# A change to a kernel

A Trainium2 kernel in Tile for eight cores. Each change is traced through the code before it is run; then its result is given, and at the end why.

## The reference

~~~python
import numpy as np
import jax
import jax.numpy as jnp
def _softmax(x, axis=-1):
    return jax.nn.softmax(x, axis=axis)
def _gelu(x):
    return jax.nn.gelu(x, approximate=True)
def _silu(x):
    return jax.nn.silu(x)
def _sigmoid(x):
    return jax.nn.sigmoid(x)
def _layernorm(x, axis=-1, eps=1e-05):
    m = jnp.mean(x, axis=axis, keepdims=True)
    v = jnp.var(x, axis=axis, keepdims=True)
    return (x - m) / jnp.sqrt(v + eps)
def _scatter_add(tgt, idx, src, axis=0):
    return tgt.at[idx].add(src)
def _segment_sum(src, seg, n):
    return jax.ops.segment_sum(src, seg, n)
kernel_name = 'mk_seq_preln_d1_jaxref_r8_f909ba'
def setup_float32(seed: int=0):
    np.random.seed(seed)
    _w = jnp.asarray
    def _L0_attn_setup():
        import jax, jax.numpy as jnp
        import numpy as np
        D_MODEL = 128
        N_HEADS = 16
        D_K = D_MODEL // N_HEADS
        B, S = (4, 256)
        key = jax.random.key(0)
        ks = jax.random.split(key, 9)
        sc = 1.0 / np.sqrt(D_MODEL)
        return {'x': jax.random.normal(ks[0], (B, S, D_MODEL), dtype=jnp.float32), 'Wq': jax.random.normal(ks[1], (D_MODEL, D_MODEL), dtype=jnp.float32) * sc, 'bq': jax.random.normal(ks[2], (D_MODEL,), dtype=jnp.float32) * 0.02, 'Wk': jax.random.normal(ks[3], (D_MODEL, D_MODEL), dtype=jnp.float32) * sc, 'bk': jax.random.normal(ks[4], (D_MODEL,), dtype=jnp.float32) * 0.02, 'Wv': jax.random.normal(ks[5], (D_MODEL, D_MODEL), dtype=jnp.float32) * sc, 'bv': jax.random.normal(ks[6], (D_MODEL,), dtype=jnp.float32) * 0.02, 'Wo': jax.random.normal(ks[7], (D_MODEL, D_MODEL), dtype=jnp.float32) * sc, 'bo': jax.random.normal(ks[8], (D_MODEL,), dtype=jnp.float32) * 0.02}
    _L0_attn_in = _L0_attn_setup()
    def _L0_ffn_setup():
        import jax, jax.numpy as jnp
        import numpy as np
        B, S, D, F, E = (8, 128, 128, 512, 8)
        EPS = 1e-05
        key = jax.random.key(0)
        ks = jax.random.split(key, 4)
        s = 0.02
        return {'input_features': jax.random.normal(ks[0], (B, S, D), jnp.float32), 'centroids': jax.random.normal(ks[1], (E, D), jnp.float32) * 0.1, 'ln_g': jnp.ones((E, D), jnp.float32), 'ln_b': jnp.zeros((E, D), jnp.float32), 'w1': jax.random.normal(ks[2], (E, D, F), jnp.float32) * s, 'b1': jnp.zeros((E, F), jnp.float32), 'w2': jax.random.normal(ks[3], (E, F, D), jnp.float32) * s, 'b2': jnp.zeros((E, D), jnp.float32)}
    _L0_ffn_in = _L0_ffn_setup()
    _d = {'L0_attn_x': _L0_attn_in['x'], 'L0_attn_Wq': _L0_attn_in['Wq'], 'L0_attn_bq': _L0_attn_in['bq'], 'L0_attn_Wk': _L0_attn_in['Wk'], 'L0_attn_bk': _L0_attn_in['bk'], 'L0_attn_Wv': _L0_attn_in['Wv'], 'L0_attn_bv': _L0_attn_in['bv'], 'L0_attn_Wo': _L0_attn_in['Wo'], 'L0_attn_bo': _L0_attn_in['bo'], 'L0_ffn_centroids': _L0_ffn_in['centroids'], 'L0_ffn_ln_g': _L0_ffn_in['ln_g'], 'L0_ffn_ln_b': _L0_ffn_in['ln_b'], 'L0_ffn_w1': _L0_ffn_in['w1'], 'L0_ffn_b1': _L0_ffn_in['b1'], 'L0_ffn_w2': _L0_ffn_in['w2'], 'L0_ffn_b2': _L0_ffn_in['b2']}
    _x0 = _d['L0_attn_x']
    _d['L0_attn_x'] = jax.random.normal(jax.random.fold_in(jax.random.key(0), 1), (4, 1024, 128), dtype=_x0.dtype)
    del _x0
    return _d
def reference_float32(L0_attn_x, L0_attn_Wq, L0_attn_bq, L0_attn_Wk, L0_attn_bk, L0_attn_Wv, L0_attn_bv, L0_attn_Wo, L0_attn_bo, L0_ffn_centroids, L0_ffn_ln_g, L0_ffn_ln_b, L0_ffn_w1, L0_ffn_b1, L0_ffn_w2, L0_ffn_b2):
    def _L0_attn_ref(x, Wq, bq, Wk, bk, Wv, bv, Wo, bo):
        import jax, jax.numpy as jnp
        import numpy as np
        D_MODEL = 128
        N_HEADS = 16
        D_K = D_MODEL // N_HEADS
        B, S = (4, 256)
        b, s, _ = x.shape
        q = (x @ Wq + bq).reshape(b, s, N_HEADS, D_K).transpose(0, 2, 1, 3)
        k = (x @ Wk + bk).reshape(b, s, N_HEADS, D_K).transpose(0, 2, 1, 3)
        v = (x @ Wv + bv).reshape(b, s, N_HEADS, D_K).transpose(0, 2, 1, 3)
        scores = jnp.einsum('bhqd,bhkd->bhqk', q, k) / jnp.sqrt(jnp.float32(D_K))
        attn = jax.nn.softmax(scores, axis=-1)
        out = jnp.einsum('bhqk,bhkd->bhqd', attn, v)
        out = out.transpose(0, 2, 1, 3).reshape(b, s, D_MODEL)
        return out @ Wo + bo
    def _L0_ffn_ref(input_features, centroids, ln_g, ln_b, w1, b1, w2, b2):
        import jax, jax.numpy as jnp
        import numpy as np
        B, S, D, F, E = (8, 128, 128, 512, 8)
        EPS = 1e-05
        x = input_features.reshape(-1, D)
        aff = jax.lax.stop_gradient(x @ centroids.T)
        eid = jnp.argmax(aff, axis=-1)
        alpha = jax.nn.sigmoid(jnp.sum(x * centroids[eid], axis=-1, keepdims=True))
        mu = jnp.mean(x, axis=-1, keepdims=True)
        var = jnp.mean((x - mu) ** 2, axis=-1, keepdims=True)
        xn = (x - mu) * jax.lax.rsqrt(var + EPS)
        xln = xn * ln_g[eid] + ln_b[eid]
        onehot = jax.nn.one_hot(eid, E, dtype=x.dtype)
        ffn = jnp.zeros_like(x)
        for e in range(E):
            h = jax.nn.relu(xln @ w1[e] + b1[e])
            ffn = ffn + onehot[:, e:e + 1] * (h @ w2[e] + b2[e])
        out = x + alpha * ffn
        return out.reshape(input_features.shape)
    x = L0_attn_x
    x = x + _L0_attn_ref(_layernorm(x, axis=-1), L0_attn_Wq, L0_attn_bq, L0_attn_Wk, L0_attn_bk, L0_attn_Wv, L0_attn_bv, L0_attn_Wo, L0_attn_bo)
    x = x + _L0_ffn_ref(_layernorm(x, axis=-1), L0_ffn_centroids, L0_ffn_ln_g, L0_ffn_ln_b, L0_ffn_w1, L0_ffn_b1, L0_ffn_w2, L0_ffn_b2)
    return x
_drawn_inputs = setup_float32
def setup_float32(seed=0):
    import zlib
    import numpy as np
    out = dict(_drawn_inputs(seed))
    spreads = {'L0_ffn_ln_g': (1.0, 0.6),
     'L0_ffn_ln_b': (0.0, 2.0),
     'L0_ffn_b1': (0.0, 0.638),
     'L0_ffn_b2': (0.0, 0.1)}
    factors = {'L0_attn_bq': 21.886, 'L0_attn_bk': 64.0}
    for name, (base, spread) in spreads.items():
        noise = np.random.default_rng([zlib.crc32(name.encode()), seed]).standard_normal(out[name].shape)
        drawn = base * np.exp(spread * noise) if base else spread * noise
        out[name] = jnp.asarray(drawn.astype(out[name].dtype))
    for name, factor in factors.items():
        out[name] = (out[name] * factor).astype(out[name].dtype)
    return out
def setup_inputs():
    return {k: jnp.asarray(v).astype(jnp.bfloat16) for k, v in setup_float32(0).items()}
def reference(**inputs):
    out = reference_float32(**{k: v.astype(jnp.float32) for k, v in inputs.items()})
    return jax.tree.map(lambda v: v.astype(jnp.bfloat16), out)
~~~

## The kernel

This version passes the check below.

~~~python
import math
from concourse import mybir
import concourse.bass as bass
from concourse.masks import make_identity
F32 = mybir.dt.float32
BF = mybir.dt.bfloat16
AF = mybir.ActivationFunctionType
OP = mybir.AluOpType
ET = mybir.EngineType
EPS = 1e-5
NE = 8
ONES2 = 1.0019378662109375
def input_shard_spec():
    return {"L0_attn_x": (("core_a", "core_b"), None, None)}
def kernel(tc, ins, outs):
    nc = tc.nc
    out = outs[0]
    x_in = ins["L0_attn_x"]
    with (
        tc.sbuf_pool(name="cst", bufs=1) as cst,
        tc.sbuf_pool(name="pp", bufs=14) as pp,
        tc.sbuf_pool(name="wk", bufs=2) as wk,
        tc.psum_pool(name="sc", bufs=3) as scp,
        tc.psum_pool(name="ms", bufs=2) as msp,
    ):
        C = lambda shape, dt, name: cst.tile(shape, dt, name=name)
        xt = C([128, 2, 2, 2, 128], BF, "xt")
        xtf = xt[:].rearrange("p a h i d -> p (a h i) d")
        xq = C([128, 2, 2, 128], BF, "xq")
        wraw = {n: C([128, 128], BF, "raw" + n) for n in ("Wq", "Wk", "Wv")}
        brow = C([1, 2, 16, 32], BF, "brow")
        bvb = C([128, 16, 8], BF, "bvb")
        wqp = C([128, 16, 32], BF, "wqp")
        wkp = C([128, 16, 32], BF, "wkp")
        epst = C([128, 1], F32, "epst")
        mhalf = C([128, 4], F32, "mhalf")
        one1 = C([1, 128], BF, "one1")
        ident = C([128, 128], BF, "ident")
        vaug = C([128, 8, 16, 32], BF, "vaug")
        wop = C([128, 4, 128], BF, "wop")
        gbc = C([128, 128], BF, "gbc")
        b1r = C([8, 512], BF, "b1r")
        w1 = C([128, NE, 512], BF, "w1")
        w2 = C([128, 4, NE, 128], BF, "w2")
        b2bc = C([128, NE, 128], BF, "b2bc")
        iota8 = C([128, 8], F32, "iota8")
        identf = C([128, 128], F32, "identf")
        ident3 = C([128, 128], BF, "ident3")
        lastr = C([128, 1], F32, "lastr")
        selc = C([8, 8, 128], BF, "selc")
        mln = C([128, NE, 128], BF, "mln")
        w1p = C([128, NE, 512], BF, "w1p")
        gT = C([128, 72], F32, "gT")
        gTb = C([128, 8], BF, "gTb")
        xT = C([128, 1024], BF, "xT")
        QT = C([128, 4, 512], BF, "QT")
        KT = C([128, 4, 1024], BF, "KT")
        bcol = C([128, 8], F32, "bcol")
        xnb = [C([128, 128], BF, f"xnb{i}") for i in range(2)]
        xbt = C([128, 128], BF, "xbt")
        st = C([128, 8, 6], F32, "st")
        mv = C([128, 8, 2], F32, "mv")
        rstd = C([128, 8], F32, "rstd")
        nmr = C([128, 8], F32, "nmr")
        xh = C([128, 8, 128], BF, "xh")
        with tc.manual_schedule():
            half_pe = nc.tensor.partition_id() % 2
            half_pool = nc.gpsimd.partition_id() % 2
            xv = x_in[0].rearrange("(h p a i) d -> a p h (i d)", h=2, a=2, i=2)
            for a in range(2):
                nc.sync.dma_start(out=xt[:, a].rearrange("p h i d -> p h (i d)"), in_=xv[a])
            for n in ("Wk", "Wq"):
                nc.scalar.dma_start(out=wraw[n][:], in_=ins["L0_attn_" + n][:, :])
            nc.scalar.preload_act_table_set("natural_log_exp_and_others")
            nc.gpsimd.memset(brow[:], 0.0)
            nc.gpsimd.memset(brow[:, 1, :, 8:9], 1.0)
            nc.sync.dma_start(out=brow[:, 1, :, 0:8], in_=ins["L0_attn_bk"][:].rearrange("(o h d) -> o h d", o=1, d=8))
            nc.sync.dma_start(out=brow[:, 0, :, 0:8], in_=ins["L0_attn_bq"][:].rearrange("(o h d) -> o h d", o=1, d=8))
            nc.sync.dma_start(out=wraw["Wv"][:], in_=ins["L0_attn_Wv"][:, :])
            nc.sync.dma_start(out=bvb[:].rearrange("p h d -> p (h d)"), in_=ins["L0_attn_bv"][:].partition_broadcast(128))
            make_identity(nc, ident[:])
            nc.gpsimd.memset(one1[:], 1.0)
            nc.gpsimd.memset(gbc[:], 0.0)
            nc.sync.dma_start(out=gbc[0:8, :], in_=ins["L0_ffn_ln_g"][:, :])
            nc.sync.dma_start(out=gbc[32:40, :], in_=ins["L0_ffn_ln_b"][:, :])
            nc.sync.dma_start(out=gbc[64:72, :], in_=ins["L0_ffn_centroids"][:, :])
            nc.sync.dma_start(out=b1r[:], in_=ins["L0_ffn_b1"][:, :])
            for e in range(0, NE, 2):
                nc.sync.dma_start(out=w1[:, e:e + 2, :], in_=ins["L0_ffn_w1"][e:e + 2, :, :].rearrange("e d f -> d e f"))
            nc.gpsimd.memset(wop[:], 0.0)
            for j in range(4):
                nc.sync.dma_start(
                    out=wop[32 * j:32 * j + 8, :, :],
                    in_=ins["L0_attn_Wo"][:, :].rearrange("(g j d) m -> j d g m", g=4, j=4)[j],
                )
            nc.sync.dma_start(out=wop[8:9, 0, :], in_=ins["L0_attn_bo"][:].rearrange("(o m) -> o m", o=1))
            nc.sync.dma_start(out=b2bc[:].rearrange("p e m -> p (e m)"), in_=ins["L0_ffn_b2"][:, :].rearrange("e m -> (e m)").partition_broadcast(128))
            for f in range(4):
                nc.sync.dma_start(out=w2[:, f], in_=ins["L0_ffn_w2"][:, f * 128:(f + 1) * 128, :].rearrange("e f m -> f e m"))
            nc.gpsimd.memset(vaug[:].bitcast(F32), ONES2)
            nc.gpsimd.memset(mhalf[:], -0.5)
            nc.gpsimd.tensor_copy(lastr[:], ident[:, 127:128])
            nc.gpsimd.tensor_scalar(ident3[:], ident[:], lastr[:], None, op0=OP.subtract)
            nc.gpsimd.memset(ident3[:, 127:128], 0.0)
            nc.gpsimd.memset(selc[:].bitcast(F32), 0.0)
            nc.gpsimd.tensor_copy(selc[:, :, 127:128].rearrange("k e o -> k (e o)"), ident[0:8, 0:8])
            nc.gpsimd.tensor_copy(identf[:], ident[:])
            nc.gpsimd.iota(iota8[:], pattern=[[1, 8]], base=0, channel_multiplier=0, allow_small_or_imprecise_dtypes=True)
            for i in range(2):
                nc.gpsimd.memset(xnb[i][:, 127:128], 1.0)
            nc.gpsimd.tensor_copy(xq[:], xt[:, :, bass.ds(half_pool, 1), :, :].rearrange("p a h i d -> p a (h i) d"))
            nc.vector.memset(epst[:], EPS)
            nc.vector.memset(wkp[:].bitcast(F32), 0.0)
            nc.vector.memset(wqp[:].bitcast(F32), 0.0)
            nc.vector.memset(xbt[:], 1.0)
            def prep_w(dst, n):
                nc.vector.tensor_copy(dst[:, :, 0:8], wraw[n][:].rearrange("p (h d) -> p h d", d=8))
            def stats(i):
                nc.vector.bn_stats(st[:, i, :], xtf[:, i, :])
            def aggr(i):
                nc.vector.bn_aggr(mv[:, i, :], st[:, i, :])
            def norm(i):
                nc.vector.tensor_scalar(xh[:, i, :], xtf[:, i, :], mv[:, i, 0:1], rstd[:, i:i + 1], op0=OP.subtract, op1=OP.mult)
            bp = msp.tile([128, 8], F32, tag="m", name="bp")
            for i in range(8):
                nc.tensor.matmul(bp[:, i:i + 1], brow[:].rearrange("o a h d -> o (a h d)")[:, i * 128:(i + 1) * 128], one1[:, 0:1], start=(i == 0), stop=True, skip_group_check=True)
            prep_w(wkp, "Wk")
            stats(0)
            stats(1)
            aggr(0)
            stats(2)
            aggr(1)
            stats(3)
            aggr(2)
            aggr(3)
            nc.scalar.activation(rstd[:, 0:4], mv[:, 0:4, 1], AF.Ln, bias=epst[:])
            nc.scalar.activation(rstd[:, 0:4], rstd[:, 0:4], AF.Exp, scale=-0.5)
            prep_w(wqp, "Wq")
            nc.vector.tensor_copy(bcol[:], bp[:])
            nc.vector.scalar_tensor_tensor(nmr[:, 2:4], mv[:, 2:4, 0], -1.0, rstd[:, 2:4], op0=OP.mult, op1=OP.mult)
            norm(0)
            norm(1)
            for i in (2, 3):
                nc.scalar.activation(xh[:, i, :], xtf[:, i, :], AF.Identity, scale=rstd[:, i:i + 1], bias=nmr[:, i:i + 1])
            tp = scp.tile([128, 512], BF, tag="s", name="tp")
            for i in range(4):
                nc.tensor.transpose(tp[:, i * 128:(i + 1) * 128], xh[:, i, :], ident[:])
            nc.vector.tensor_copy(xT[:, 0:256], tp[:, 0:256])
            nc.scalar.copy(xT[:, 256:512], tp[:, 256:512])
            wqf = wqp[:].rearrange("p h d -> p (h d)")
            wkf = wkp[:].rearrange("p h d -> p (h d)")
            xTv = xT[:].rearrange("p (a h n) -> p a h n", a=2, h=2)
            def bias_add(dst, src, b):
                nc.vector.tensor_scalar(dst, src, b, None, op0=OP.add)
            kps = scp.tile([128, 512], F32, tag="s", name="kps")
            nc.tensor.matmul(kps[:], wkf[:, 0:128], xT[:, 0:512], start=True, stop=True)
            qps = scp.tile([128, 256], F32, tag="s", name="qps")
            nc.tensor.matmul(qps[:], wqf[:, 0:128], xTv[:, 0, bass.ds(half_pe, 1), :], start=True, stop=True)
            bias_add(KT[:, 0, 0:256], kps[:, 0:256], bcol[:, 4:5])
            nc.scalar.activation(KT[:, 0, 256:512], kps[:, 256:512], AF.Identity, bias=bcol[:, 4:5])
            bias_add(QT[:, 0, 0:256], qps[:], bcol[:, 0:1])
        def proj_q(g, a):
            ps = msp.tile([128, 256], F32, tag="m", name="qps")
            nc.tensor.matmul(ps[:], wqf[:, g * 128:(g + 1) * 128], xTv[:, a, bass.ds(half_pe, 1), :], start=True, stop=True)
            bias_add(QT[:, g, a * 256:(a + 1) * 256], ps[:], bcol[:, g:g + 1])
        def proj_k(g, a):
            ps = msp.tile([128, 512], F32, tag="m", name="kps")
            nc.tensor.matmul(ps[:], wkf[:, g * 128:(g + 1) * 128], xT[:, a * 512:(a + 1) * 512], start=True, stop=True)
            bias_add(KT[:, g, a * 512:(a + 1) * 512], ps[:], bcol[:, 4 + g:5 + g])
        def ln_b():
            for i in range(4, 8):
                stats(i)
                aggr(i)
            nc.gpsimd.tensor_scalar(rstd[:, 4:8], mv[:, 4:8, 1], EPS, None, op0=OP.add)
            nc.gpsimd.tensor_tensor(rstd[:, 4:8], rstd[:, 4:8], mhalf[:], op=OP.pow)
        def ln_c():
            for i in range(4, 8):
                norm(i)
            tp = msp.tile([128, 512], BF, tag="m", name="tp")
            for i in range(4):
                nc.tensor.transpose(tp[:, i * 128:(i + 1) * 128], xh[:, 4 + i, :], ident[:])
            nc.vector.tensor_copy(xT[:, 512:1024], tp[:])
        def proj_v(a):
            ps = msp.tile([128, 4, 16, 8], F32, tag="m", name="vps")
            for i in range(4):
                nc.tensor.matmul(ps[:, i].rearrange("p h d -> p (h d)"), xT[:, (a * 4 + i) * 128:(a * 4 + i + 1) * 128], wraw["Wv"][:], start=True, stop=True)
            nc.vector.tensor_tensor(
                vaug[:, a * 4:a * 4 + 4, :, 0:8], ps[:],
                bvb[:].unsqueeze(1).to_broadcast([128, 4, 16, 8]), op=OP.add)
        sc_scale = 1.0 / math.sqrt(8.0)
        order = [(0, g, a) for a in range(2) for g in range(4)]
        order += [(t, g, a) for t in range(1, 4) for g in range(4) for a in range(2)]
        P = {}
        def scores(t, g, a):
            ss = [scp.tile([128, 2, 512], F32, tag="s", name="s") for _ in range(2)]
            for u in range(4):
                for j in range(4):
                    kt = a * 4 + u
                    nc.tensor.matmul(
                        ss[j // 2][:, j % 2, u * 128:(u + 1) * 128],
                        KT[32 * j:32 * j + 32, g, kt * 128:(kt + 1) * 128],
                        QT[32 * j:32 * j + 32, g, t * 128:(t + 1) * 128],
                        start=True, stop=True,
                    )
            ps = []
            for s in ss:
                p = pp.tile([128, 2, 512], BF, tag="p", name="p")
                nc.scalar.activation(p[:], s[:], AF.Exp, scale=sc_scale)
                ps.append(p)
            P[(t, g, a)] = ps
        obs = {}
        def pv(t, g):
            o = msp.tile([128, 128], F32, tag="m", name="o")
            for a in range(2):
                ps = P.pop((t, g, a))
                for u in range(4):
                    for j in range(4):
                        nc.tensor.matmul(
                            o[32 * j:32 * j + 32, :], vaug[:, a * 4 + u, 4 * g + j, :],
                            ps[j // 2][:, j % 2, u * 128:(u + 1) * 128],
                            start=(a == 0 and u == 0), stop=(a == 1 and u == 3),
                        )
            ot = wk.tile([128, 4, 32], F32, tag="ot", name="ot")
            nc.vector.transpose(ot[:].rearrange("p a d -> p (a d)"), o[:])
            rc = wk.tile([128, 4], F32, tag="rc", name="rc")
            nc.vector.reciprocal(rc[:], ot[:, :, 8])
            on = wk.tile([128, 4, 32], BF, tag="on", name="on")
            nc.vector.tensor_tensor(on[:], ot[:], rc[:].unsqueeze(2).to_broadcast([128, 4, 32]), op=OP.mult)
            ob = wk.tile([128, 128], BF, tag=f"ob{g}", name="ob")
            nc.vector.transpose(ob[:], on[:].rearrange("p a d -> p (a d)"))
            obs[(t, g)] = ob
        def setup_slices():
            def s_gbc():
                ps = msp.tile([128, 128], BF, tag="m", name="gps")
                nc.tensor.transpose(ps[:], gbc[:], ident[:])
                nc.vector.tensor_copy(gT[:], ps[:, 0:72])
                nc.vector.tensor_copy(gTb[:], ps[:, 0:8])
                nc.gpsimd.tensor_tensor(mln[:], ident3[:].unsqueeze(1).to_broadcast([128, NE, 128]), gTb[:].unsqueeze(2).to_broadcast([128, NE, 128]), op=OP.mult)
                nc.gpsimd.tensor_copy(mln[:, :, 127:128].rearrange("p e o -> p (e o)"), gT[:, 32:40])
            yield s_gbc
            for e in range(NE):
                def s_w(e=e):
                    ps = msp.tile([128, 512], F32, tag="m", name="w1ps")
                    nc.tensor.matmul(ps[:], mln[:, e, :], w1[:, e, :], start=True, stop=False)
                    nc.tensor.matmul(ps[:], selc[:, e, :], b1r[:], start=False, stop=True)
                    nc.vector.tensor_copy(w1p[:, e, :], ps[:])
                yield s_w
        every = [cst.tile([128, 8, 128], BF, name=f"every{t}") for t in range(4)]
        mine = [cst.tile([128, 128], BF, name=f"mine{t}") for t in range(4)]
        class Post:
            def __init__(self, t, cc, tail=False):
                self.t, self.cc, self.tail = t, cc, tail
            def ps(self, shape, dt, name):
                if self.tail:
                    return scp.tile(shape, dt, tag="s", name=name)
                return msp.tile(shape, dt, tag="m", name=name)
            def outp(self):
                t = self.t
                ps = self.ps([128, 128], F32, "ops")
                for g in range(4):
                    nc.tensor.matmul(ps[:], obs[(t, g)][:], wop[:, g, :], start=(g == 0), stop=(g == 3))
                x1 = wk.tile([128, 128], F32, tag="x1", name="x1")
                nc.vector.tensor_tensor(x1[:], ps[:], xq[:, t // 2, t % 2, :], op=OP.add)
                s6 = wk.tile([128, 6], F32, tag="s6", name="s6")
                nc.vector.bn_stats(s6[:], x1[:])
                m2 = wk.tile([128, 2], F32, tag="m2", name="m2")
                nc.vector.bn_aggr(m2[:], s6[:])
                ve = wk.tile([128, 2], F32, tag="ve", name="ve")
                nc.vector.tensor_scalar(ve[:, 0:1], m2[:, 1:2], EPS, None, op0=OP.add)
                nc.vector.tensor_scalar(ve[:, 1:2], m2[:, 1:2], 1.0 + EPS, EPS * EPS, op0=OP.mult, op1=OP.add)
                r2 = wk.tile([128, 2], F32, tag="r2", name="r2")
                if self.tail:
                    lv = wk.tile([128, 2], F32, tag="lv", name="lv")
                    nc.scalar.activation(lv[:], ve[:], AF.Ln)
                    nc.scalar.activation(r2[:], lv[:], AF.Exp, scale=-0.5)
                else:
                    nc.gpsimd.tensor_tensor(r2[:], ve[:], mhalf[:, 0:2], op=OP.pow)
                xn = wk.tile([128, 128], F32, tag="xn", name="xn")
                nc.vector.tensor_scalar(xn[:], x1[:], m2[:, 0:1], r2[:, 1:2], op0=OP.subtract, op1=OP.mult)
                xb = xnb[t % 2]
                if not self.tail:
                    nc.gpsimd.tensor_copy(xb[:, 0:127], xn[:, 0:127])
                rho = wk.tile([128, 1], F32, tag="rho", name="rho")
                nc.vector.scalar_tensor_tensor(rho[:], ve[:, 1:2], r2[:, 0:1], r2[:, 1:2], op0=OP.mult, op1=OP.mult)
                xs = wk.tile([128, 128], F32, tag="xs", name="xs")
                nc.gpsimd.tensor_scalar(xs[:], x1[:], m2[:, 0:1], r2[:, 0:1], op0=OP.subtract, op1=OP.mult)
                nc.gpsimd.tensor_add(xs[:], xs[:], x1[:])
                self.xn, self.xs, self.rho, self.xb = xn, xs, rho, xb
            def tr(self):
                ps = self.ps([128, 128], F32, "xnps")
                nc.tensor.transpose(ps[:], self.xn[:], identf[:])
                xnf = wk.tile([128, 128], F32, tag="xnf", name="xnf")
                nc.vector.tensor_copy(xnf[:], ps[:])
                self.xnf = xnf
                if self.tail:
                    nc.scalar.copy(xbt[0:127, :], ps[0:127, :])
            def route(self):
                t = self.t
                ps = self.ps([128, 8], F32, "afps")
                nc.tensor.matmul(ps[:], self.xnf[:], gT[:, 64:72], start=True, stop=True)
                af = wk.tile([128, 8], F32, tag="af", name="af")
                nc.vector.tensor_copy(af[:], ps[:])
                m8 = wk.tile([128, 8], F32, tag="m8", name="m8")
                i8 = wk.tile([128, 8], mybir.dt.uint32, tag="i8", name="i8")
                nc.vector.max_with_indices(out_max=m8[:], out_indices=i8[:], in_=af[:])
                i0 = wk.tile([128, 1], F32, tag="i0", name="i0")
                nc.vector.tensor_copy(i0[:], i8[:, 0:1])
                oh = wk.tile([128, 8], F32, tag="oh", name="oh")
                nc.vector.tensor_scalar(oh[:], iota8[:], i0[:], None, op0=OP.is_equal)
                if not self.tail:
                    ohb = wk.tile([128, 8], BF, tag="ohb", name="ohb")
                    nc.vector.tensor_copy(ohb[:], oh[:])
                    dm = wk.tile([128, NE, 128], BF, tag="dm", name="dm")
                    nc.vector.tensor_tensor(dm[:], ident[:].unsqueeze(1).to_broadcast([128, NE, 128]), ohb[:].unsqueeze(2).to_broadcast([128, NE, 128]), op=OP.mult)
                    self.dm = dm
                z = wk.tile([128, 1], F32, tag="z", name="z")
                nc.vector.tensor_scalar(z[:], m8[:, 0:1], self.rho[:], -80.0, op0=OP.mult, op1=OP.max)
                ez = wk.tile([128, 1], F32, tag="ez", name="ez")
                nc.scalar.activation(ez[:], z[:], AF.Exp, scale=-1.0)
                nc.vector.tensor_scalar(ez[:], ez[:], 1.0, None, op0=OP.add)
                nc.vector.reciprocal(ez[:], ez[:])
                am = wk.tile([128, 8], F32, tag="am", name="am")
                nc.vector.tensor_scalar(am[:], oh[:], ez[:], None, op0=OP.mult)
                self.am = am
                if self.tail:
                    return
                bt = wk.tile([128, NE, 128], F32, tag="bt", name="bt")
                nc.gpsimd.tensor_tensor(bt[:], b2bc[:], am[:].unsqueeze(2).to_broadcast([128, NE, 128]), op=OP.mult)
                nc.gpsimd.tensor_add(bt[:, 0:4, :], bt[:, 0:4, :], bt[:, 4:8, :])
                nc.gpsimd.tensor_add(bt[:, 0:2, :], bt[:, 0:2, :], bt[:, 2:4, :])
                nc.gpsimd.tensor_add(bt[:, 0, :], bt[:, 0, :], bt[:, 1, :])
                nc.gpsimd.tensor_add(self.xs[:], self.xs[:], bt[:, 0, :])
            def xm(self, q):
                if q == 0:
                    self.xmt = wk.tile([128, NE, 128], BF, tag="xm", name="xm")
                    self.ht = wk.tile([128, 4, 128], BF, tag="ht", name="ht")
                ps = self.ps([128, 4, 128], F32, "xmps")
                nc.tensor.matmul(ps[:], self.xb[:], self.dm[:, 4 * q:4 * q + 4, :], start=True, stop=True)
                nc.vector.tensor_copy(self.xmt[:, 4 * q:4 * q + 4, :], ps[:])
            def h(self, f):
                ps = self.ps([128, 128], F32, "hps")
                for e in range(NE):
                    nc.tensor.matmul(ps[:], w1p[:, e, f * 128:(f + 1) * 128], self.xmt[:, e, :], start=(e == 0), stop=(e == NE - 1))
                nc.vector.tensor_scalar(self.ht[:, f, :], ps[:], 0.0, None, op0=OP.max)
            def y(self, q):
                ps = self.ps([128, 2, 128], F32, "yps")
                for f in range(4):
                    nc.tensor.matmul(ps[:], self.ht[:, f, :], w2[:, f, 2 * q:2 * q + 2, :], start=(f == 0), stop=(f == 3))
                self.comb(ps, 2 * q)
            def comb(self, ps, e0):
                for i in range(2):
                    e = e0 + i
                    dst = mine[self.t] if e == NE - 1 else self.xs
                    nc.vector.scalar_tensor_tensor(dst[:], ps[:, i, :], self.am[:, e:e + 1], self.xs[:], op0=OP.mult, op1=OP.add)
                if e0 == NE - 2:
                    cc, t = self.cc, self.t
                    cc.remote_dma_broadcast_einops(every[t][:], mine[t][:], remote_sem=cc.sems[t], repeat="R p f -> S p R f")
                    cc.wait_inc(cc.sems[t], 16, acquire=[every[t][:]])
                    nc.sync.dma_start(out=oview[:, 0:4, t, :], in_=every[t][:, 0:4, :])
                    (nc.scalar if self.tail else nc.sync).dma_start(out=oview[:, 4:8, t, :], in_=every[t][:, 4:8, :])
            def dense(self):
                hts = []
                for e in range(NE):
                    ps = self.ps([128, 4, 128], F32, "hps")
                    for f in range(4):
                        nc.tensor.matmul(ps[:, f, :], w1p[:, e, f * 128:(f + 1) * 128], xbt[:], start=True, stop=True)
                    ht = wk.tile([128, 4, 128], BF, tag=f"hd{e}", name="hd")
                    if e % 2 == 0:
                        nc.scalar.activation(ht[:], ps[:], AF.Relu)
                    else:
                        nc.vector.tensor_scalar(ht[:], ps[:], 0.0, None, op0=OP.max)
                    hts.append(ht)
                for q in range(4):
                    ps = self.ps([128, 2, 128], F32, "yps")
                    nc.tensor.matmul(ps[:], one1[:], b2bc[0:1, 2 * q:2 * q + 2, :], start=True, stop=False, skip_group_check=True)
                    for i in range(2):
                        e = 2 * q + i
                        for f in range(4):
                            nc.tensor.matmul(ps[:, i, :], hts[e][:, f, :], w2[:, f, e, :], start=False, stop=(f == 3), skip_group_check=True)
                    self.comb(ps, 2 * q)
        oview = out[:, :, :].rearrange("b (h p t) d -> p (b h) t d", h=2, t=4)
        with tc.collective(replica_groups=[list(range(8))], shared_outs=[e[:] for e in every], sems=4) as cc:
            with tc.manual_schedule(engines={ET.PE, ET.Activation}):
                todo = {k: [] for k in range(0, 40)}
                def at(k, *fns):
                    todo[k].extend(fns)
                L = lambda f, *a: (lambda: f(*a))
                at(0, L(proj_k, 1, 0), L(proj_q, 1, 0), ln_b)
                at(1, L(proj_k, 2, 0), L(proj_q, 2, 0), ln_c)
                at(2, L(proj_k, 3, 0), L(proj_q, 3, 0), L(proj_k, 0, 1))
                at(3, L(proj_v, 0), L(proj_k, 1, 1))
                at(4, L(proj_k, 2, 1), L(proj_v, 1))
                at(5, L(proj_k, 3, 1), L(proj_q, 0, 1))
                at(6, L(proj_q, 1, 1))
                at(7, L(proj_q, 2, 1))
                at(8, L(proj_q, 3, 1))
                sl = list(setup_slices())
                at(6, sl[0])
                for e, k in enumerate([9, 10, 10, 11, 12, 12, 13, 14]):
                    at(k, sl[1 + e])
                for g in range(4):
                    todo[6 + g].insert(0, L(pv, 0, g))
                    for t in range(1, 4):
                        todo[8 * t + 2 * g + 3].insert(0, L(pv, t, g))
                posts = [Post(t, cc) for t in range(3)] + [Post(3, cc, True)]
                def place(p, b, plan):
                    for k, names in plan.items():
                        for nm in names.split():
                            f = getattr(p, nm.rstrip("0123456789"))
                            at(b + k, L(f, int(nm[-1])) if nm[-1].isdigit() else f)
                place(posts[0], 10, {0: "outp", 2: "tr", 3: "route", 5: "xm0", 6: "xm1", 7: "h0", 8: "h1 h2", 9: "h3", 10: "y0 y1", 11: "y2", 12: "y3"})
                place(posts[1], 18, {0: "outp", 2: "tr", 3: "route", 5: "xm0", 6: "xm1 h0", 7: "h1", 8: "h2 h3", 9: "y0", 10: "y1 y2", 11: "y3"})
                place(posts[2], 26, {0: "outp", 2: "tr", 3: "route", 5: "xm0", 6: "xm1 h0 h1"})
                for k in range(0, 33):
                    if k < 32:
                        scores(*order[k])
                    for fn in todo[k]:
                        fn()
                p2, p3 = posts[2], posts[3]
                pv(3, 3)
                p2.h(2)
                p2.h(3)
                p3.outp()
                for q in range(4):
                    p2.y(q)
                p3.tr()
                p3.route()
                p3.dense()
~~~

## The check

Each version is built for the chip and then run in the instruction-level simulator with its race detector on. The run must end, and the outputs must be finite and agree with the reference within bounds. A version can fail by a data race, a semaphore race, a deadlock, NaN or inf, wrong values, a read of memory that it has not written, or a refusal by the build. The simulator fills memory that was never written with NaN and refuses most reads of bytes that still belong to an earlier tile. Tile gives a tile its slot at its first write; tiles of one tag take their slots in the order in which the code first writes them, while other ready work may be reordered; a deadlock over slots is found when the kernel is built.

## Change 1, to the kernel above

~~~diff
--- before.py
+++ after.py
@@ -9,6 +9,7 @@
 ET = mybir.EngineType
 EPS = 1e-5
 NE = 8
+AVG2 = 0.0078276395797729492
 ONES2 = 1.0019378662109375
 def input_shard_spec():
     return {"L0_attn_x": (("core_a", "core_b"), None, None)}
@@ -39,7 +40,8 @@
         vaug = C([128, 8, 16, 32], BF, "vaug")
         wop = C([128, 4, 128], BF, "wop")
         gbc = C([128, 128], BF, "gbc")
-        b1r = C([8, 512], BF, "b1r")
+        b1r = C([128, 512], BF, "b1r")
+        avg = C([128, 128], BF, "avg")
         w1 = C([128, NE, 512], BF, "w1")
         w2 = C([128, 4, NE, 128], BF, "w2")
         b2bc = C([128, NE, 128], BF, "b2bc")
@@ -47,7 +49,7 @@
         identf = C([128, 128], F32, "identf")
         ident3 = C([128, 128], BF, "ident3")
         lastr = C([128, 1], F32, "lastr")
-        selc = C([8, 8, 128], BF, "selc")
+        selc = C([128, 8, 128], BF, "selc")
         mln = C([128, NE, 128], BF, "mln")
         w1p = C([128, NE, 512], BF, "w1p")
         gT = C([128, 72], F32, "gT")
@@ -65,15 +67,14 @@
         xh = C([128, 8, 128], BF, "xh")
         with tc.manual_schedule():
             half_pe = nc.tensor.partition_id() % 2
-            half_pool = nc.gpsimd.partition_id() % 2
             xv = x_in[0].rearrange("(h p a i) d -> a p h (i d)", h=2, a=2, i=2)
             for a in range(2):
                 nc.sync.dma_start(out=xt[:, a].rearrange("p h i d -> p h (i d)"), in_=xv[a])
             for n in ("Wk", "Wq"):
                 nc.scalar.dma_start(out=wraw[n][:], in_=ins["L0_attn_" + n][:, :])
             nc.scalar.preload_act_table_set("natural_log_exp_and_others")
-            nc.gpsimd.memset(brow[:], 0.0)
-            nc.gpsimd.memset(brow[:, 1, :, 8:9], 1.0)
+            nc.vector.memset(brow[:].bitcast(F32), 0.0)
+            nc.vector.memset(brow[:, 1, :, 8:9], 1.0)
             nc.sync.dma_start(out=brow[:, 1, :, 0:8], in_=ins["L0_attn_bk"][:].rearrange("(o h d) -> o h d", o=1, d=8))
             nc.sync.dma_start(out=brow[:, 0, :, 0:8], in_=ins["L0_attn_bq"][:].rearrange("(o h d) -> o h d", o=1, d=8))
             nc.sync.dma_start(out=wraw["Wv"][:], in_=ins["L0_attn_Wv"][:, :])
@@ -81,10 +82,12 @@
             make_identity(nc, ident[:])
             nc.gpsimd.memset(one1[:], 1.0)
             nc.gpsimd.memset(gbc[:], 0.0)
+            nc.gpsimd.memset(b1r[:].bitcast(F32), 0.0)
+            nc.gpsimd.memset(avg[:].bitcast(F32), AVG2)
             nc.sync.dma_start(out=gbc[0:8, :], in_=ins["L0_ffn_ln_g"][:, :])
             nc.sync.dma_start(out=gbc[32:40, :], in_=ins["L0_ffn_ln_b"][:, :])
             nc.sync.dma_start(out=gbc[64:72, :], in_=ins["L0_ffn_centroids"][:, :])
-            nc.sync.dma_start(out=b1r[:], in_=ins["L0_ffn_b1"][:, :])
+            nc.sync.dma_start(out=b1r[0:8, :], in_=ins["L0_ffn_b1"][:, :])
             for e in range(0, NE, 2):
                 nc.sync.dma_start(out=w1[:, e:e + 2, :], in_=ins["L0_ffn_w1"][e:e + 2, :, :].rearrange("e d f -> d e f"))
             nc.gpsimd.memset(wop[:], 0.0)
@@ -103,11 +106,12 @@
             nc.gpsimd.tensor_scalar(ident3[:], ident[:], lastr[:], None, op0=OP.subtract)
             nc.gpsimd.memset(ident3[:, 127:128], 0.0)
             nc.gpsimd.memset(selc[:].bitcast(F32), 0.0)
-            nc.gpsimd.tensor_copy(selc[:, :, 127:128].rearrange("k e o -> k (e o)"), ident[0:8, 0:8])
+            nc.gpsimd.tensor_copy(selc[:, :, 127:128].rearrange("k e o -> k (e o)"), ident[:, 0:8])
             nc.gpsimd.tensor_copy(identf[:], ident[:])
             nc.gpsimd.iota(iota8[:], pattern=[[1, 8]], base=0, channel_multiplier=0, allow_small_or_imprecise_dtypes=True)
             for i in range(2):
                 nc.gpsimd.memset(xnb[i][:, 127:128], 1.0)
+            half_pool = nc.gpsimd.partition_id() % 2
             nc.gpsimd.tensor_copy(xq[:], xt[:, :, bass.ds(half_pool, 1), :, :].rearrange("p a h i d -> p a (h i) d"))
             nc.vector.memset(epst[:], EPS)
             nc.vector.memset(wkp[:].bitcast(F32), 0.0)
@@ -136,29 +140,35 @@
             nc.scalar.activation(rstd[:, 0:4], mv[:, 0:4, 1], AF.Ln, bias=epst[:])
             nc.scalar.activation(rstd[:, 0:4], rstd[:, 0:4], AF.Exp, scale=-0.5)
             prep_w(wqp, "Wq")
+            nc.vector.scalar_tensor_tensor(nmr[:, 3:4], mv[:, 3:4, 0], -1.0, rstd[:, 3:4], op0=OP.mult, op1=OP.mult)
+            for i in range(3):
+                norm(i)
+            nc.scalar.activation(xh[:, 3, :], xtf[:, 3, :], AF.Identity, scale=rstd[:, 3:4], bias=nmr[:, 3:4])
+            tp = scp.tile([128, 2, 1024], BF, tag="s", name="tp")
+            for i in range(4):
+                nc.tensor.transpose(tp[:, i // 2, (i % 2) * 128:(i % 2 + 1) * 128], xh[:, i, :], ident[:])
+            nc.vector.tensor_copy(xT[:, 0:256], tp[:, 0, 0:256])
+            nc.scalar.copy(xT[:, 256:512], tp[:, 1, 0:256])
             nc.vector.tensor_copy(bcol[:], bp[:])
-            nc.vector.scalar_tensor_tensor(nmr[:, 2:4], mv[:, 2:4, 0], -1.0, rstd[:, 2:4], op0=OP.mult, op1=OP.mult)
-            norm(0)
-            norm(1)
-            for i in (2, 3):
-                nc.scalar.activation(xh[:, i, :], xtf[:, i, :], AF.Identity, scale=rstd[:, i:i + 1], bias=nmr[:, i:i + 1])
-            tp = scp.tile([128, 512], BF, tag="s", name="tp")
-            for i in range(4):
-                nc.tensor.transpose(tp[:, i * 128:(i + 1) * 128], xh[:, i, :], ident[:])
-            nc.vector.tensor_copy(xT[:, 0:256], tp[:, 0:256])
-            nc.scalar.copy(xT[:, 256:512], tp[:, 256:512])
             wqf = wqp[:].rearrange("p h d -> p (h d)")
             wkf = wkp[:].rearrange("p h d -> p (h d)")
             xTv = xT[:].rearrange("p (a h n) -> p a h n", a=2, h=2)
             def bias_add(dst, src, b):
                 nc.vector.tensor_scalar(dst, src, b, None, op0=OP.add)
-            kps = scp.tile([128, 512], F32, tag="s", name="kps")
-            nc.tensor.matmul(kps[:], wkf[:, 0:128], xT[:, 0:512], start=True, stop=True)
+            kps = scp.tile([128, 2, 512], F32, tag="s", name="kps")
+            for i in range(2):
+                nc.tensor.matmul(kps[:, i, 0:256], wkf[:, 0:128], xT[:, i * 256:(i + 1) * 256], start=True, stop=True)
             qps = scp.tile([128, 256], F32, tag="s", name="qps")
             nc.tensor.matmul(qps[:], wqf[:, 0:128], xTv[:, 0, bass.ds(half_pe, 1), :], start=True, stop=True)
-            bias_add(KT[:, 0, 0:256], kps[:, 0:256], bcol[:, 4:5])
-            nc.scalar.activation(KT[:, 0, 256:512], kps[:, 256:512], AF.Identity, bias=bcol[:, 4:5])
+            bias_add(KT[:, 0, 0:256], kps[:, 0, 0:256], bcol[:, 4:5])
+            nc.scalar.activation(KT[:, 0, 256:512], kps[:, 1, 0:256], AF.Identity, bias=bcol[:, 4:5])
             bias_add(QT[:, 0, 0:256], qps[:], bcol[:, 0:1])
+            kps1 = msp.tile([128, 512], F32, tag="m", name="kps1")
+            nc.tensor.matmul(kps1[:], wkf[:, 128:256], xT[:, 0:512], start=True, stop=True)
+            bias_add(KT[:, 1, 0:512], kps1[:], bcol[:, 5:6])
+            qps1 = msp.tile([128, 256], F32, tag="m", name="qps1")
+            nc.tensor.matmul(qps1[:], wqf[:, 128:256], xTv[:, 0, bass.ds(half_pe, 1), :], start=True, stop=True)
+            bias_add(QT[:, 1, 0:256], qps1[:], bcol[:, 1:2])
         def proj_q(g, a):
             ps = msp.tile([128, 256], F32, tag="m", name="qps")
             nc.tensor.matmul(ps[:], wqf[:, g * 128:(g + 1) * 128], xTv[:, a, bass.ds(half_pe, 1), :], start=True, stop=True)
@@ -283,8 +293,10 @@
                 rho = wk.tile([128, 1], F32, tag="rho", name="rho")
                 nc.vector.scalar_tensor_tensor(rho[:], ve[:, 1:2], r2[:, 0:1], r2[:, 1:2], op0=OP.mult, op1=OP.mult)
                 xs = wk.tile([128, 128], F32, tag="xs", name="xs")
-                nc.gpsimd.tensor_scalar(xs[:], x1[:], m2[:, 0:1], r2[:, 0:1], op0=OP.subtract, op1=OP.mult)
-                nc.gpsimd.tensor_add(xs[:], xs[:], x1[:])
+                ab = wk.tile([128, 2], F32, tag="ab", name="ab")
+                nc.vector.tensor_scalar(ab[:, 0:1], r2[:, 0:1], 1.0, None, op0=OP.add)
+                nc.vector.scalar_tensor_tensor(ab[:, 1:2], m2[:, 0:1], -1.0, r2[:, 0:1], op0=OP.mult, op1=OP.mult)
+                nc.gpsimd.tensor_scalar(xs[:], x1[:], ab[:, 0:1], ab[:, 1:2], op0=OP.mult, op1=OP.add)
                 self.xn, self.xs, self.rho, self.xb = xn, xs, rho, xb
             def tr(self):
                 ps = self.ps([128, 128], F32, "xnps")
@@ -305,13 +317,11 @@
                 nc.vector.max_with_indices(out_max=m8[:], out_indices=i8[:], in_=af[:])
                 i0 = wk.tile([128, 1], F32, tag="i0", name="i0")
                 nc.vector.tensor_copy(i0[:], i8[:, 0:1])
-                oh = wk.tile([128, 8], F32, tag="oh", name="oh")
+                oh = wk.tile([128, 8], BF, tag="oh", name="oh")
                 nc.vector.tensor_scalar(oh[:], iota8[:], i0[:], None, op0=OP.is_equal)
                 if not self.tail:
-                    ohb = wk.tile([128, 8], BF, tag="ohb", name="ohb")
-                    nc.vector.tensor_copy(ohb[:], oh[:])
                     dm = wk.tile([128, NE, 128], BF, tag="dm", name="dm")
-                    nc.vector.tensor_tensor(dm[:], ident[:].unsqueeze(1).to_broadcast([128, NE, 128]), ohb[:].unsqueeze(2).to_broadcast([128, NE, 128]), op=OP.mult)
+                    nc.gpsimd.tensor_tensor(dm[:], ident[:].unsqueeze(1).to_broadcast([128, NE, 128]), oh[:].unsqueeze(2).to_broadcast([128, NE, 128]), op=OP.mult)
                     self.dm = dm
                 z = wk.tile([128, 1], F32, tag="z", name="z")
                 nc.vector.tensor_scalar(z[:], m8[:, 0:1], self.rho[:], -80.0, op0=OP.mult, op1=OP.max)
@@ -337,47 +347,61 @@
                 ps = self.ps([128, 4, 128], F32, "xmps")
                 nc.tensor.matmul(ps[:], self.xb[:], self.dm[:, 4 * q:4 * q + 4, :], start=True, stop=True)
                 nc.vector.tensor_copy(self.xmt[:, 4 * q:4 * q + 4, :], ps[:])
-            def h(self, f):
-                ps = self.ps([128, 128], F32, "hps")
-                for e in range(NE):
-                    nc.tensor.matmul(ps[:], w1p[:, e, f * 128:(f + 1) * 128], self.xmt[:, e, :], start=(e == 0), stop=(e == NE - 1))
-                nc.vector.tensor_scalar(self.ht[:, f, :], ps[:], 0.0, None, op0=OP.max)
-            def y(self, q):
-                ps = self.ps([128, 2, 128], F32, "yps")
+            def h(self, f, n=1):
+                ps = self.ps([128, n, 128], F32, "hps")
+                for i in range(n):
+                    for e in range(NE):
+                        nc.tensor.matmul(ps[:, i, :], w1p[:, e, (f + i) * 128:(f + i + 1) * 128], self.xmt[:, e, :], start=(e == 0), stop=(e == NE - 1))
+                nc.vector.tensor_scalar(self.ht[:, f:f + n, :], ps[:], 0.0, None, op0=OP.max)
+            def hh(self, q):
+                self.h(2 * q, 2)
+            def y(self, q, n=2):
+                ps = self.ps([128, n, 128], F32, "yps")
                 for f in range(4):
-                    nc.tensor.matmul(ps[:], self.ht[:, f, :], w2[:, f, 2 * q:2 * q + 2, :], start=(f == 0), stop=(f == 3))
-                self.comb(ps, 2 * q)
-            def comb(self, ps, e0):
-                for i in range(2):
+                    nc.tensor.matmul(ps[:], self.ht[:, f, :], w2[:, f, 2 * q:2 * q + n, :], start=(f == 0), stop=(f == 3))
+                self.comb(ps, 2 * q, n)
+            def yy(self, q):
+                self.y(2 * q, 4)
+            def comb(self, ps, e0, n):
+                for i in range(n):
                     e = e0 + i
                     dst = mine[self.t] if e == NE - 1 else self.xs
                     nc.vector.scalar_tensor_tensor(dst[:], ps[:, i, :], self.am[:, e:e + 1], self.xs[:], op0=OP.mult, op1=OP.add)
-                if e0 == NE - 2:
+                if e0 + n == NE:
                     cc, t = self.cc, self.t
                     cc.remote_dma_broadcast_einops(every[t][:], mine[t][:], remote_sem=cc.sems[t], repeat="R p f -> S p R f")
                     cc.wait_inc(cc.sems[t], 16, acquire=[every[t][:]])
                     nc.sync.dma_start(out=oview[:, 0:4, t, :], in_=every[t][:, 0:4, :])
-                    (nc.scalar if self.tail else nc.sync).dma_start(out=oview[:, 4:8, t, :], in_=every[t][:, 4:8, :])
+                    (nc.scalar if t == 3 else nc.sync).dma_start(out=oview[:, 4:8, t, :], in_=every[t][:, 4:8, :])
             def dense(self):
-                hts = []
-                for e in range(NE):
-                    ps = self.ps([128, 4, 128], F32, "hps")
-                    for f in range(4):
-                        nc.tensor.matmul(ps[:, f, :], w1p[:, e, f * 128:(f + 1) * 128], xbt[:], start=True, stop=True)
-                    ht = wk.tile([128, 4, 128], BF, tag=f"hd{e}", name="hd")
-                    if e % 2 == 0:
-                        nc.scalar.activation(ht[:], ps[:], AF.Relu)
-                    else:
-                        nc.vector.tensor_scalar(ht[:], ps[:], 0.0, None, op0=OP.max)
-                    hts.append(ht)
-                for q in range(4):
-                    ps = self.ps([128, 2, 128], F32, "yps")
-                    nc.tensor.matmul(ps[:], one1[:], b2bc[0:1, 2 * q:2 * q + 2, :], start=True, stop=False, skip_group_check=True)
+                hts = {}
+                def hd(e):
+                    ps = scp.tile([128, 2, 4, 128], F32, tag="s", name="hps")
+                    for i in range(2):
+                        for f in range(4):
+                            nc.tensor.matmul(ps[:, i, f, :], w1p[:, e + i, f * 128:(f + 1) * 128], xbt[:], start=True, stop=True)
+                        ht = wk.tile([128, 4, 128], BF, tag=f"hd{e + i}", name="hd")
+                        if i == 0:
+                            nc.scalar.activation(ht[:], ps[:, i], AF.Relu)
+                        else:
+                            nc.vector.tensor_scalar(ht[:], ps[:, i], 0.0, None, op0=OP.max)
+                        hts[e + i] = ht
+                def yd(q):
+                    ps = msp.tile([128, 2, 128], F32, tag="m", name="yps")
+                    nc.tensor.matmul(ps[:], avg[:], b2bc[:, 2 * q:2 * q + 2, :], start=True, stop=False, skip_group_check=True)
                     for i in range(2):
                         e = 2 * q + i
                         for f in range(4):
                             nc.tensor.matmul(ps[:, i, :], hts[e][:, f, :], w2[:, f, e, :], start=False, stop=(f == 3), skip_group_check=True)
-                    self.comb(ps, 2 * q)
+                    self.comb(ps, 2 * q, 2)
+                hd(0)
+                hd(2)
+                hd(4)
+                yd(0)
+                hd(6)
+                yd(1)
+                yd(2)
+                yd(3)
         oview = out[:, :, :].rearrange("b (h p t) d -> p (b h) t d", h=2, t=4)
         with tc.collective(replica_groups=[list(range(8))], shared_outs=[e[:] for e in every], sems=4) as cc:
             with tc.manual_schedule(engines={ET.PE, ET.Activation}):
@@ -385,32 +409,32 @@
                 def at(k, *fns):
                     todo[k].extend(fns)
                 L = lambda f, *a: (lambda: f(*a))
-                at(0, L(proj_k, 1, 0), L(proj_q, 1, 0), ln_b)
-                at(1, L(proj_k, 2, 0), L(proj_q, 2, 0), ln_c)
-                at(2, L(proj_k, 3, 0), L(proj_q, 3, 0), L(proj_k, 0, 1))
-                at(3, L(proj_v, 0), L(proj_k, 1, 1))
-                at(4, L(proj_k, 2, 1), L(proj_v, 1))
-                at(5, L(proj_k, 3, 1), L(proj_q, 0, 1))
-                at(6, L(proj_q, 1, 1))
-                at(7, L(proj_q, 2, 1))
-                at(8, L(proj_q, 3, 1))
+                at(0, L(proj_k, 2, 0), L(proj_q, 2, 0), ln_b)
+                at(1, L(proj_k, 3, 0), L(proj_q, 3, 0))
+                at(2, ln_c, L(proj_k, 0, 1), L(proj_v, 0))
+                at(3, L(proj_k, 1, 1), L(proj_k, 2, 1))
+                at(4, L(proj_v, 1), L(proj_k, 3, 1))
+                at(5, L(proj_q, 0, 1), L(proj_q, 1, 1))
+                at(6, L(proj_q, 2, 1))
+                at(7, L(proj_q, 3, 1))
                 sl = list(setup_slices())
-                at(6, sl[0])
-                for e, k in enumerate([9, 10, 10, 11, 12, 12, 13, 14]):
-                    at(k, sl[1 + e])
+                at(8, sl[0])
                 for g in range(4):
                     todo[6 + g].insert(0, L(pv, 0, g))
                     for t in range(1, 4):
                         todo[8 * t + 2 * g + 3].insert(0, L(pv, t, g))
                 posts = [Post(t, cc) for t in range(3)] + [Post(3, cc, True)]
-                def place(p, b, plan):
+                def place(b, plan):
                     for k, names in plan.items():
                         for nm in names.split():
+                            p, nm = posts[int(nm[0])], nm[1:]
                             f = getattr(p, nm.rstrip("0123456789"))
                             at(b + k, L(f, int(nm[-1])) if nm[-1].isdigit() else f)
-                place(posts[0], 10, {0: "outp", 2: "tr", 3: "route", 5: "xm0", 6: "xm1", 7: "h0", 8: "h1 h2", 9: "h3", 10: "y0 y1", 11: "y2", 12: "y3"})
-                place(posts[1], 18, {0: "outp", 2: "tr", 3: "route", 5: "xm0", 6: "xm1 h0", 7: "h1", 8: "h2 h3", 9: "y0", 10: "y1 y2", 11: "y3"})
-                place(posts[2], 26, {0: "outp", 2: "tr", 3: "route", 5: "xm0", 6: "xm1 h0 h1"})
+                for e, k in enumerate([10, 11, 12, 13, 14, 14, 16, 17]):
+                    at(k, sl[1 + e])
+                place(0, {10: "0outp", 12: "0tr", 13: "0route", 15: "0xm0", 16: "0xm1",
+                          18: "0hh0 1outp", 20: "0hh1 1tr", 21: "1route", 22: "0yy0", 23: "1xm0", 24: "0yy1 1xm1",
+                          25: "1h0", 26: "1h1 2outp", 27: "1h2", 28: "1h3 2tr", 29: "2route 1y0", 30: "1y1 1y2", 31: "2xm0 1y3", 32: "2xm1 2h0 2h1"})
                 for k in range(0, 33):
                     if k < 32:
                         scores(*order[k])
@@ -418,6 +442,7 @@
                         fn()
                 p2, p3 = posts[2], posts[3]
                 pv(3, 3)
+                p2.tail = True
                 p2.h(2)
                 p2.h(3)
                 p3.outp()
~~~

### Trace

1. Diff, in order.
   - `AVG2` is a new float constant.
   - `b1r` and `selc` grow from 8 to 128 partitions; `avg` [128,128] BF is new.
   - `half_pool` is read later.
   - The `brow` memsets move from gpsimd to vector.
   - New gpsimd memsets fill `b1r` and `avg`; the b1 DMA now targets `b1r[0:8]`.
   - `selc` is copied from `ident[:, 0:8]`.
   - Prologue: `norm` handles i=0..2 and the scalar engine i=3; `tp` and `kps` span two banks; `bcol` is copied later; `kps1` and `qps1` are new under tag "m".
   - `outp`: new `ab`, one gpsimd operation for `xs`.
   - `route`: `oh` is BF, `ohb` is gone, `dm` moves to gpsimd.
   - `h`, `y` and `comb` take a width; `hh` and `yy` are new; the last DMA's engine is chosen by `t == 3`.
   - `dense` splits into `hd` (tag "s") and `yd` (tag "m"), with `avg` and full `b2bc`.
   - The plan of `at` and `place` is rewritten, and `p2.tail = True` is set near the end.

2. `brow`: `nc.vector.memset(brow[:].bitcast(F32), 0.0)` covers 1024 bf16 as 512 words, then column 8 of half 1 gets 1.0. Both DMAs write columns 0:8 afterwards in program order, and Tile adds the waits for the overlap with the first memset. Every byte that the `bp` matmuls read is written.

3. `selc` and `b1r` with K=128: could rows 8..127 add garbage? `selc` is zeroed, then column 127 of block e receives `ident[k, e]`, which is zero for k >= 8. `b1r` is zeroed before the DMA fills rows 0:8. The product is b1[e] in row 127 only, as before.

4. `avg`: which bf16 values does `nc.gpsimd.memset(avg[:].bitcast(F32), AVG2)` leave?
   - `ONES2` is the model: 1.0019378662109375 = 1 + 16256/2^23, and 16256 = 0x3F80, so the word is 0x3F803F80. Both halves are bf16 1.0.
   - `AVG2` × 128 = 1.0019378662109375, with the same fraction 0x3F80. The exponent field is 127 − 7 = 120, giving high bits 0x3C00. The word is therefore 0x3C003F80.
   - The high half, 0x3C00, is 1/128. The low half, 0x3F80, is 1.0. A word with 1/128 in both halves is 0x3C003C00, about 0.00782681, and the constant is 0.00782764.
   - So `avg` alternates along the free dimension: 1.0 in one column of each pair and 1/128 in the other.

5. Its use: `nc.tensor.matmul(ps[:], avg[:], b2bc[:, 2*q:2*q+2, :], start=True, ...)`. The Trainium skill's tensor-engine page gives lhsT.T @ rhs, so out[m, n] = sum over 128 partitions of avg[k, m] · b2bc[k, n]. `b2bc` holds the same b2 row in every partition, through `partition_broadcast(128)`.
   - For the 1/128 columns the sum is b2. For the 1.0 columns it is 128 · b2.
   - Does anything later rewrite `avg` or scale the result? No other line writes `avg`. The following matmuls use `start=False` and add to this seed. `comb` multiplies by `self.am[:, e:e+1]` and adds `xs`.
   - With b2 spread 0.1, half of the 128 tokens of tile t=3 get about 127 × 0.1 × alpha too much for the chosen expert. With alpha a sigmoid, that is several units against outputs of order one. The values stay finite.

6. Could an earlier failure hide this? PSUM: pool "sc" has 3 slots of two banks (`tp` is 2×1024×2 = 4096 B, `kps` 4096 B, `hd` tile 2×4×128×4 = 4096 B). Pool "ms" has 2 banks. The total is 8. `yy` writes 4×128 fp32 = 512 columns, exactly one bank.

7. Prologue slots of tag "m": `bp`, `kps1`, `qps1`. `qps1` takes `bp`'s slot, released by `nc.vector.tensor_copy(bcol[:], bp[:])`. That copy depends only on the `bp` matmuls and stands before the bias_adds, so no cycle forms. `tp` and `kps` put the vector half in bank 0 and the scalar half in bank 1, which keeps these two readers in different banks.

8. Projection order:
   - g=1, a=0 comes from `kps1` and `qps1`, before scores k=1. g=2 is at(0), before k=2; g=3 is at(1), before k=3.
   - KT a=1: g=0 in at(2), g=1 and g=2 in at(3), g=3 in at(4), ahead of k=4..7.
   - QT a=1 ends in at(7), before k=16. `ln_c` precedes proj_k(0,1) and proj_v(0) in at(2). proj_v(1) in at(4) precedes pv(0,0) at 6.

9. Posts: the last `s_w` is at 17 and the first `hh` at 18. outp at 10, 18 and 26 follows pv at 9, 17 and 25. Name parsing takes nm[0] as the post and the last digit as the argument, so "0yy1" calls `yy(1)`, hence `y(2, 4)`, with e0 + n = 8 closing post 0. `xs`, `am`, `xm` and `ht` have two slots: post 2 takes post 0's after 0yy1 at 24 (xs at 26), and post 3's `xs` follows 1y3 at 31.

10. Operands: `xs` = x1·(1+r) − m·r equals the old (x1−m)·r + x1; both pointer scalars are F32 from `ab`, written by vector just before. `oh` in BF holds exact 0 and 1. `dm` on gpsimd reads only SBUF. `hh` runs two groups in one bank in sequence; group 0 is complete before the second start clears the bits, and clearing does not change data.

11. Tail: `hd(6)` takes the slot of `hd(0)`, freed by its two relu readers, while `yd` uses tag "m", so no wait loops back. In `yd`, the seed is the only start in its bank. `p2.tail = True` moves post 2's tiles to tag "s", and `t == 3` keeps post 2's DMA on sync.

12. Weighing: slots, order, banks and operands close. The `avg` word is certain on every schedule and corrupts alternate tokens of the t=3 tile on every core. The forecast is finite, wrong output values.

Verdict before the run: it gives wrong values (chance of passing: 3 in 100).

### Result

The version gave wrong values.

~~~text
AssertionError: relative error 1.800244e+00 > 2e-2
assert 1.8002443406862265 < 0.02
~~~

## Trying a fix

Steps 4 and 5 found this fault: AVG2 leaves 1.0 in every other bf16 of avg, so the b2 seed in yd is 128 times too large for alternate tokens of tile 3. The message's 1.800244e+00 against 2e-2 fits it. The repair needs the word 0x3C003C00.

~~~diff
--- before.py
+++ after.py
@@ -10,5 +10,5 @@
 EPS = 1e-5
 NE = 8
-AVG2 = 0.0078276395797729492
+AVG2 = 0.00782680511474609375
 ONES2 = 1.0019378662109375
 def input_shard_spec():
~~~

The word 0x3C003C00 is 2^-7 × (1 + 15360/2^23) = 0.00782680511474609375, exact in fp32, and both halves read as bf16 1/128. Each product with a bf16 b2 value is exact and 128 of them sum to b2 in every column. No tile, slot or order changes. The remaining risk is a second, smaller value error that the large one hid, for instance in the tail or in the shared h and y groups; the trace finds none, so a pass is likely. Chance of passing: 95 in 100.

The patched version passed the check.

The run confirms that the constant alone was the fault: with one literal changed, all outputs agree within bounds, though the patched version was not run on a chip. The patch cures it, adds no order and gives up no part of change 1. Another place to mend is the seed matmul in `yd`, which could again take `one1[:]` with `b2bc[0:1, ...]`, at the price of dropping the `avg` form.

## Why change 1 failed

The rule is bf16 bit layout, which is plain arithmetic, together with `lhsT.T @ rhs`, which the Trainium skill's tensor-engine page states. Before change 1 the seed used `one1[:]` with `b2bc[0:1, ...]`, one row at weight 1.0, so no packed constant was involved. A chip would compute the same wrong sum (not run).

The trace in hindsight. The forecast was right. Steps 4 and 5 decided it, and both hold: the packed word with its two unequal halves, and the 128-row sum that follows from it. The value that step 4 says is needed, about 0.00782681, is the constant of the patch. The patched version differs from the failing one only in that constant, so its pass settles, within the simulator, the doubts that steps 6 to 11 closed over slots, projection order, post order and the tail.

To carry over. When a bf16 tile is filled by an fp32 memset through `bitcast(F32)`, expand the constant to its 32-bit word and read both 16-bit halves as bf16, especially where the constant was adapted from one that packs another value.
